# A change to a kernel

A Trainium2 kernel in raw Bass. Each change is traced through the code before it is run; then its result is given, and at the end why.

## The inputs

From the reference program:

~~~python
kernel_name = 'mk_adaln_d1_jaxref_r8_616be5'
~~~

The reference program's inputs, by name, type and shape:

~~~text
L0_attn_x: float32 [8, 512, 128]
L0_attn_Wq: float32 [128, 128]
L0_attn_Wk: float32 [128, 128]
L0_attn_Wv: float32 [128, 128]
L0_attn_Wo: float32 [128, 128]
L0_ffn_Wqkv: float32 [6, 128, 3072]
L0_ffn_q_scale: float32 [6, 64]
L0_ffn_k_scale: float32 [6, 64]
L0_ffn_Wo: float32 [6, 1024, 128]
L0_ffn_ln_g: float32 [6, 128]
L0_ffn_ln_b: float32 [6, 128]
L0_ffn_W1: float32 [6, 128, 682]
L0_ffn_b1: float32 [6, 682]
L0_ffn_W2: float32 [6, 341, 128]
L0_ffn_b2: float32 [6, 128]
L0_c: float32 [8, 128]
L0_wmod: float32 [128, 768]
~~~

## The kernel

This version passes the check below. Parts that the changes do not touch are left out, as marked.

~~~python
import concourse.bass as bass
from concourse import mybir
from contextlib import ExitStack
import math
import numpy as np
BATCH, TOKENS, DIM = 8, 512, 128
P = 128
TILES = TOKENS // P
A_HEADS = 16
A_HDIM = DIM // A_HEADS
DEPTH, HEADS, HDIM, WINDOW = 6, 16, 64, 32
INNER = HEADS * HDIM
FF = int(DIM * 4 * 2 / 3)
PAIRS = HEADS // 2
KEYS = 2 * WINDOW
# ... lines 16 to 22 left out
def constants():
    f = np.float32
    out = {"ident": np.eye(P, dtype=f)}
# ... lines 26 to 32 left out
    for g in range(4):
        for hh in range(4):
            for d in range(A_HDIM):
                src, dst = A_HDIM * (4 * g + hh) + d, 32 * hh + d
# ... lines 37 to 55 left out
    b = np.arange(KEYS)[None, :]
# ... lines 57 to 59 left out
    out["masks"] = m.astype(mybir.dt.np(mybir.dt.bfloat16))
    return out
LAST_STEP = NT + 6
def ring_order():
    out = []
    for g in range(-1, LAST_STEP + 1):
        mine = [("V0", g - 1), ("V1", g - 1), ("O0", g - 2), ("O1", g - 2), ("T0", g), ("T1", g), ("T2", g), ("T3", g),
                ("P0", g - 1), ("P1", g - 1)]
        out += [(name, k) for name, k in mine if 0 <= k < NT]
    return out
RING = {fill: i for i, fill in enumerate(ring_order())}
def program(nc, t_in, out):
    f32, f32r, bf16 = mybir.dt.float32, mybir.dt.float32r, mybir.dt.bfloat16
    ALU, ACT, AX = mybir.AluOpType, mybir.ActivationFunctionType, mybir.AxisListType
    def need(eng, sem, value):
        if not isinstance(value, int) or value > 0:
            eng.wait_ge(sem, value)
    ctx = ExitStack()
    with ctx:
        def alloc(stack):
            return (lambda n, s, d=f32: stack.enter_context(nc.sbuf_tensor(n, s, d)),
                    lambda n, s, d=f32: stack.enter_context(nc.psum_tensor(n, s, d)),
                    lambda n: stack.enter_context(nc.semaphore(n)))
        sb, _, _ = alloc(ctx)
        resT = sb("resT", [P, BATCH, TOKENS])
        ident = sb("ident", [P, P])
        masks = sb("masks", [P, 2 * KEYS + 3 * P], bf16)
        win_mask = [masks[:, KEYS:2 * KEYS]] + [masks[:, 0:KEYS]] * (TILES - 1)
        causal_mask = masks[:, 2 * KEYS:2 * KEYS + P]
        causal_keys = masks[:, 2 * KEYS + P:2 * KEYS + 2 * P]
        ident_bf = masks[:, 2 * KEYS + 2 * P:2 * KEYS + 3 * P]
        mod = sb("mod", [P, 6, BATCH])
        vecs = sb("vecs", [P, VECS, DEPTH])
        x_attended = nc.dram_tensor("x_attended", (P, BATCH * TILES, DIM), f32, kind="Internal").ap()
        part_a(nc, t_in, alloc, need, x_attended, resT, ident, masks, causal_mask, causal_keys, ident_bf, mod, vecs)
        part_b(nc, t_in, alloc, need, resT, ident, win_mask, ident_bf, vecs)
        part_c(nc, out, alloc, need, x_attended, resT, ident, mod)
CUBIC = math.sqrt(0.375)
RSQRT_PARTS = 2
RSQRT_STEPS = 1 + 4 + 3
def rsqrt(nc, dve, x, y, t, sem, base):
    first_guess(nc, x, y, sem)
    cubic(nc, dve, x, y, t, sem, base)
    newton(nc, dve, x, y, t, sem, base)
    dve.wait_ge(sem, base + RSQRT_STEPS)
def first_guess(nc, x, y, sem):
    i32, ALU = mybir.dt.int32, mybir.AluOpType
    nc.vector.tensor_scalar(y.bitcast(i32), x.bitcast(i32), -0.5, float(0x5F3759DF), ALU.mult, ALU.add).then_inc(sem, 1)
def cubic(nc, dve, x, y, t, sem, base):
    ALU = mybir.AluOpType
    dve.wait_ge(sem, base + 1)
    nc.vector.tensor_tensor(t, y, y, ALU.mult).then_inc(sem, 1)
    dve.wait_ge(sem, base + 2)
    nc.vector.scalar_tensor_tensor(t, t, CUBIC, x, ALU.mult, ALU.mult).then_inc(sem, 1)
    dve.wait_ge(sem, base + 3)
    nc.vector.scalar_tensor_tensor(t, t, -1.25 / CUBIC, t, ALU.add, ALU.mult).then_inc(sem, 1)
    dve.wait_ge(sem, base + 4)
    nc.vector.scalar_tensor_tensor(y, t, 1.875, y, ALU.add, ALU.mult).then_inc(sem, 1)
def newton(nc, dve, x, y, t, sem, base):
    ALU = mybir.AluOpType
    dve.wait_ge(sem, base + 5)
    nc.vector.tensor_tensor(t, y, y, ALU.mult).then_inc(sem, 1)
    dve.wait_ge(sem, base + 6)
# ... lines 123 to 145 stand in the diff
        mine = [("h", batch_at(s, H_AT)), ("q", batch_at(s, Q_AT)), ("qr", batch_at(s, QR_AT)),
                ("k", batch_at(s, K_AT)), ("kr", batch_at(s, KR_AT)), ("v", batch_at(s, V_AT)),
                ("stackq", group_at(s, STACKQ_AT)), ("stackk", group_at(s, STACKK_AT)),
                ("stack2", group_at(s, STACK2_AT)), ("turn", group_at(s, TURN_AT)), ("back", group_at(s, BACK_AT)),
                ("y", batch_at(s, Y_AT)), ("yt", batch_at(s, YT_AT)), ("h2", batch_at(s, H2_AT))]
        out += [(name, k) for name, k in mine if k is not None]
    return out
BY_VECTOR = ("q", "qr", "k", "kr", "turn", "back", "yt")
GEN = {fill: i for i, fill in enumerate(gen_order())}
GEN_ACT = {fill: i for i, fill in enumerate(f for f in gen_order() if f[0] not in BY_VECTOR)}
GEN_DVE = {fill: i for i, fill in enumerate(f for f in gen_order() if f[0] in BY_VECTOR)}
GEN_LIST = gen_order()
# ... lines 158 to 164 stand in the diff
def part_a(nc, t_in, alloc, need, x_attended, resT, ident, masks, causal_mask, causal_keys, ident_bf, mod, vecs):
    f32, f32r, bf16 = mybir.dt.float32, mybir.dt.float32r, mybir.dt.bfloat16
    ALU, ACT, AX = mybir.AluOpType, mybir.ActivationFunctionType, mybir.AxisListType
    ctx = ExitStack()
    with ctx:
        sb, ps, sem = alloc(ctx)
        xtok = sb("xtok", [P, BATCH * TILES, DIM])
        w_raw = sb("w_raw", [P, 4, P])
        wT = sb("wT", [P, 6, P])
        wmod = sb("wmod", [P, 6, P])
        c_row = sb("c_row", [BATCH, P])
        cT = sb("cT", [P, BATCH])
        sgn = sb("sgn", [P, 2, BATCH])
        rope = sb("rope", [P, 4, TOKENS])
        sel_raw = sb("sel_raw", [P, 20, P])
        sel = sb("sel", [P, 20, P], f32r)
        one = sb("one", [P, 1])
        rows = sb("rows", [DEPTH, 3 * P + 2 * FF])
        stats = sb("stats", [P, TILES, 6])
        mv = sb("mv", [P, TILES, 2])
        rstd = sb("rstd", [P, TILES])
        var = sb("var", [P, TILES])
        var_t = sb("var_t", [P, TILES])
        xn = sb("xn", [P, TILES, P])
        hT = sb("hT", [P, TOKENS])
        ahead_mod = sb("ahead_mod", [P, 2])
        after_mod = sb("after_mod", [P, 4])
        rot1 = sb("rot1", [P, 2, TOKENS])
        rot2 = sb("rot2", [P, 2, TOKENS])
        qk_hi = sb("qk_hi", [P, 2, 2, TOKENS], f32r)
        qk_lo = sb("qk_lo", [P, 2, 2, TOKENS], f32r)
        qG = sb("qG", [P, Q_HOMES, TOKENS], f32r)
        kG = sb("kG", [P, K_HOMES, 4, TOKENS], f32r)
        q2 = sb("q2", [P, 2, TOKENS], f32r)
        negmax = sb("negmax", [P, 2, TILES, P])
        wo_rows = sb("wo_rows", [P, 4, P])
        values = sb("values", [P, 2, TILES, A_HEADS, 32])
        probT = sb("probT", [P, 3, 4, TOKENS])
# ... lines 203 to 205 left out
        oN = sb("oN", [P, GROUPS, TOKENS])
        yT = sb("yT", [P, TOKENS])
        tm = [ps(f"tm{i}", [P, TOKENS]) for i in range(3)]
        km = [ps(f"km{i}", [P, TOKENS]) for i in range(2)]
# ... lines 210 to 214 left out
        mod_p = sem("mod_p"); mod_e = sem("mod_e"); mod_d = sem("mod_d"); sel_d = sem("sel_d")
        rot_w = sem("rot_w"); vec_e = sem("vec_e"); vec_z = sem("vec_z"); clear_d = sem("clear_d"); clear_k = sem("clear_k"); wo_p = sem("wo_p"); wo_d = sem("wo_d")
        st = sem("st"); passed = sem("passed"); rstd_d = sem("rstd_d"); nrm = sem("nrm"); ahead_d = sem("ahead_d"); after_d = sem("after_d")
        g_fill = sem("g_fill"); g_act = sem("g_act"); g_dve = sem("g_dve")
        rope_a = sem("rope_a"); hi_d = sem("hi_d"); lo_d = sem("lo_d")
        tm_full = sem("tm_full"); max_d = sem("max_d"); km_full = sem("km_full"); exp_d = sem("exp_d")
# ... lines 221 to 225 left out
        xv = t_in["L0_attn_x"].rearrange("b (t p) d -> p (b t) d", p=P)
        @block.sync
        def _(sp):
            sp.dma_start(c_row[:, :], t_in["L0_c"]).then_inc(loaded, 16)
            for i, w in enumerate(("Wq", "Wk", "Wv", "Wo")):
                sp.dma_start(w_raw[:, i, :], t_in["L0_attn_" + w]).then_inc(loaded, 16)
            sp.dma_start(ident[:, :], t_in["ident"]).then_inc(loaded, 16)
            sp.dma_start(masks[:, :], t_in["masks"]).then_inc(loaded, 16)
            sp.dma_start(wmod[:, :, :], t_in["L0_wmod"].rearrange("k (m f) -> k m f", m=6)).then_inc(loaded, 16)
            sp.dma_start(rows[:, 0:P], t_in["L0_ffn_ln_g"]).then_inc(loaded, 16)
            sp.dma_start(rows[:, P:2 * P], t_in["L0_ffn_ln_b"]).then_inc(loaded, 16)
            sp.dma_start(rows[:, 2 * P:3 * P], t_in["L0_ffn_b2"]).then_inc(loaded, 16)
            sp.dma_start(rows[:, 3 * P:], t_in["L0_ffn_b1"]).then_inc(loaded, 16)
            sp.dma_start(rope[:, :, :], t_in["a_rope"]).then_inc(loaded, 16)
            sp.dma_start(sel_raw[:, :, :], t_in["a_sel"].rearrange("p g s f -> p (g s) f")).then_inc(loaded, 16)
            sp.dma_start(one[:, :], t_in["a_one"]).then_inc(loaded, 16)
            sp.dma_start(xtok[:, :, :], xv).then_inc(x_in, 16)
            for b in range(BATCH):
                sp.wait_ge(g_dve, GEN_DVE["yt", b] + 1)
                tiles = slice(b * TILES, (b + 1) * TILES)
                sp.dma_start(x_attended[:, tiles, :], xtok[:, tiles, :]).then_inc(kept, 16)
# ... lines 247 to 251 left out
        def _(pe):
            pe.wait_ge(loaded, NLOAD)
            for i in range(4):
                nc.tensor.transpose(tm[0][:, i * P:(i + 1) * P], w_raw[:, i, :], ident[:, :])
            nc.tensor.transpose(tm[1][:, 0:BATCH], c_row[:, :], ident[0:BATCH, 0:BATCH]).then_inc(tr_w, 1)
            for i, (o, w) in enumerate(pieces):
                last = nc.tensor.transpose(tm[2][0:w, 8 * i:8 * i + DEPTH], rows[:, o:o + w],
                                           ident[0:DEPTH, 0:DEPTH])
            last.then_inc(tr_v, 1)
            pe.wait_ge(ev_w, 1)
            for g in range(4):
                last = nc.tensor.matmul(tm[0][:, g * P:(g + 1) * P], sel_raw[:, 5 * g + 4, :], wT[:, 3, :], start=True, stop=True)
            last.then_inc(wo_p, 1)
            pe.wait_ge(silu_d, 1)
            for m in range(6):
                last = nc.tensor.matmul(gen[0][:, m * BATCH:(m + 1) * BATCH], wmod[:, m, :], cT[:, :],
                                        start=True, stop=True)
            last.then_inc(mod_p, 1)
            pe.wait_ge(mod_d, 5)
            pe.wait_ge(rot_w, 4)
            pe.wait_ge(sel_d, 1)
            pe.wait_ge(vec_e, VECS)
            pe.wait_ge(wo_d, 1)
            pe.wait_ge(clear_d, 3)
            def begin(name, k):
                i = GEN[name, k]
                if i >= 2:
                    user = GEN_LIST[i - 2]
                    if user[0] in BY_VECTOR:
                        pe.wait_ge(g_dve, GEN_DVE[user] + 1)
                    else:
                        pe.wait_ge(g_act, GEN_ACT[user] + 1)
                return gen[i % 2]
            def four_turns(bank, src):
                for j in range(TILES):
                    last = nc.tensor.transpose(bank[:, j * P:(j + 1) * P], src(j), ident[:, :])
                last.then_inc(g_fill, 1)
# ... lines 289 to 299 left out
            def stack(bank, gr, c, stop):
                b, g = divmod(gr, GROUPS)
                nc.tensor.matmul(bank[:, :], sel[:, 5 * g + 2 * c, :], qk_hi[:, b % 2, c, :], start=True, stop=False)
                return nc.tensor.matmul(bank[:, :], sel[:, 5 * g + 2 * c + 1, :], qk_lo[:, b % 2, c, :], start=False, stop=stop)
            def stack_rows(name, gr, c):
                bank = begin(name, gr)
                if c == 0:
                    pe.wait_ge(lo_d, 2 * (gr // GROUPS) + 1)
                else:
                    pe.wait_ge(lo_d, 2 * (gr // GROUPS) + 2)
                stack(bank, gr, c, True).then_inc(g_fill, 1)
            def stack_with_max(gr):
                bank = begin("stack2", gr)
                stack(bank, gr, 0, False)
                pe.wait_ge(max_d, PER * (gr + 1))
                for j in range(TILES):
                    last = nc.tensor.matmul(bank[:, j * P:(j + 1) * P], negmax[:, gr % 2, j, :], ident[:, :],
                                            start=False, stop=(j == TILES - 1))
# ... lines 318 to 345 stand in the diff
                    pe.wait_ge(g_act, GEN_ACT["v", b] + 1)
                pe.sem_inc(pe_passed, 1)
                width = TOKENS - k * P
                for hh in range(4):
                    last = nc.tensor.matmul(po[32 * hh:32 * hh + 32, k * P:TOKENS], values[:, b % 2, k, 4 * g + hh, :],
                                            probT[:, (4 * gr + k) % 3, hh, 0:width], start=(k == 0), stop=True,
                                            skip_group_check=True)
                last.then_inc(w_done, 1)
            for s in A_SLOTS:
                b = batch_at(s, H_AT)
                if b is not None:
                    bank = begin("h", b)
                    pe.wait_ge(nrm, TILES * (NORMS.index(("h", b)) + 1))
                    four_turns(bank, lambda j: xn[:, j, :])
                for name, off, w in (("q", Q_AT, 0), ("qr", QR_AT, 4), ("k", K_AT, 1), ("kr", KR_AT, 5)):
                    if batch_at(s, off) is not None:
                        project(name, batch_at(s, off), w)
                if batch_at(s, V_AT) is not None:
                    value_rows(batch_at(s, V_AT))
                if group_at(s, STACKQ_AT) is not None:
                    stack_rows("stackq", group_at(s, STACKQ_AT), 0)
                if group_at(s, STACKK_AT) is not None:
                    stack_rows("stackk", group_at(s, STACKK_AT), 1)
                if group_at(s, STACK2_AT) is not None:
                    stack_with_max(group_at(s, STACK2_AT))
                gr = group_at(s, TURN_AT)
# ... lines 372 to 375 left out
                gr = group_at(s, BACK_AT)
# ... lines 377 to 380 left out
                b = batch_at(s, Y_AT)
                if b is not None:
                    bank = begin("y", b)
                    pe.wait_ge(g_dve, GEN_DVE["back", GROUPS * b + GROUPS - 1] + 1)
                    for g in range(GROUPS):
                        last = nc.tensor.matmul(bank[:, :], wo_rows[:, g, :], oN[:, g, :], start=(g == 0), stop=(g == GROUPS - 1))
                    last.then_inc(g_fill, 1)
                b = batch_at(s, YT_AT)
                if b is not None:
                    bank = begin("yt", b)
                    pe.wait_ge(g_act, GEN_ACT["y", b] + 1)
                    four_turns(bank, lambda j: yT[:, j * P:(j + 1) * P])
                b = batch_at(s, H2_AT)
                if b is not None:
                    bank = begin("h2", b)
                    pe.wait_ge(nrm, TILES * (NORMS.index(("h2", b)) + 1))
                    four_turns(bank, lambda j: xn[:, j, :])
                if 0 <= s < NU:
# ... lines 399 to 407 stand in the diff
            nc.scalar.activation(wT[:, 0:4, :], tm[0][:, :].rearrange("p (i f) -> p i f", i=4), ACT.Copy).then_inc(ev_w, 1)
            nc.scalar.activation(cT[:, :], tm[1][:, 0:BATCH], ACT.Silu).then_inc(silu_d, 1)
            act.wait_ge(loaded, NLOAD)
            nc.scalar.activation(sel[:, :, :], sel_raw[:, :, :], ACT.Copy).then_inc(sel_d, 1)
            act.wait_ge(wo_p, 1)
            nc.scalar.activation(wo_rows[:, :, :], tm[0][:, :].rearrange("p (i f) -> p i f", i=4), ACT.Copy).then_inc(wo_d, 1)
            act.wait_ge(clear_d, 3)
            def filled(name, k):
                act.wait_ge(g_fill, GEN[name, k] + 1)
                return gbank(name, k)
            for s in A_SLOTS:
                b = batch_at(s, H_AT + 1)
                if b is not None:
                    bank = filled("h", b)
                    act.wait_ge(ahead_d, b + 1)
                    nc.scalar.activation(hT[:, :], bank[:, :], ACT.Identity, bias=ahead_mod[:, 0:1],
                                         scale=ahead_mod[:, 1:2]).then_inc(g_act, 1)
                b = batch_at(s, V_AT + 1)
                if b is not None:
                    bank = filled("v", b)
                    need(act, w_done, 16 * (b - 1))
                    nc.scalar.activation(values[:, b % 2, :, :, 0:A_HDIM], bank[:, :].rearrange(
                        "p (t h d) -> p t h d", t=TILES, h=A_HEADS), ACT.Copy).then_inc(g_act, 1)
                gr = group_at(s, STACKQ_AT + 1)
                if gr is not None:
                    bank = filled("stackq", gr)
                    nc.scalar.activation(qG[:, gr % Q_HOMES, :], bank[:, :], ACT.Copy).then_inc(g_act, 1)
                for hh in range(4):
                    gr = group_at(s, STACKK_AT + 1 + hh)
                    if gr is not None:
                        bank = filled("stackk", gr)
                        if gr < K_HOMES:
                            act.wait_ge(clear_k, gr + 1)
                        r = slice(32 * hh, 32 * hh + 32)
                        last = nc.scalar.activation(kG[r, gr % K_HOMES, hh, :], bank[r, :], ACT.Identity, bias=one[r, 0:1])
                        if hh == 3:
                            last.then_inc(g_act, 1)
                gr = group_at(s, STACK2_AT + 1)
                if gr is not None:
                    bank = filled("stack2", gr)
                    nc.scalar.activation(q2[:, gr % 2, :], bank[:, :], ACT.Copy).then_inc(g_act, 1)
                b = batch_at(s, Y_AT + 1)
                if b is not None:
                    bank = filled("y", b)
                    act.wait_ge(after_d, b + 1)
                    nc.scalar.activation(yT[:, :], bank[:, :], ACT.Copy, scale=after_mod[:, 0:1]).then_inc(g_act, 1)
                b = batch_at(s, H2_AT + 1)
                if b is not None:
                    bank = filled("h2", b)
                    nc.scalar.activation(resT[:, b, :], bank[:, :], ACT.Identity, bias=after_mod[:, 1:2],
                                         scale=after_mod[:, 2:3]).then_inc(g_act, 1)
                for c, off in ((0, Q_AT + 5), (1, K_AT + 5)):
                    b = batch_at(s, off)
                    if b is not None:
                        act.wait_ge(rope_a, 2 * b + c + 1)
# ... lines 463 to 469 stand in the diff
                        act.wait_ge(g_dve, GEN_DVE["back", gr - 2] + 1)
                    nc.scalar.activation(oT[:, gr % 2, :], po[:, :], ACT.Copy).then_inc(o_out, 1)
# ... lines 472 to 484 stand in the diff
            nc.gpsimd.memset(negmax[:, :, :, :], 0.0).then_inc(clear_d, 1)
            pool.wait_ge(clear_d, 2)
            nc.gpsimd.memset(values[:, :, :, :, A_HDIM:A_HDIM + 1], 1.0).then_inc(clear_d, 1)
            for s in A_SLOTS:
                for c, off in ((0, QR_AT + 2), (1, KR_AT + 2)):
                    b = batch_at(s, off)
                    if b is not None:
                        pool.wait_ge(g_dve, GEN_DVE[("qr", "kr")[c], b] + 1)
                        nc.gpsimd.tensor_tensor(rot1[:, c, :], rot1[:, c, :], rot2[:, c, :], ALU.add).then_inc(rope_a, 1)
                for c, off in ((0, Q_AT + 6), (1, K_AT + 6)):
                    b = batch_at(s, off)
                    if b is not None:
                        pool.wait_ge(hi_d, 2 * b + c + 1)
                        nc.gpsimd.tensor_tensor(qk_lo[:, b % 2, c, :], rot1[:, c, :], qk_hi[:, b % 2, c, :].bitcast(f32),
                                                ALU.subtract).then_inc(lo_d, 1)
                gr = group_at(s, TURN_AT + 2)
                if gr is not None:
# ... lines 502 to 504 left out
                    nc.gpsimd.tensor_copy(rden_w[:, gr % 2, :, :, :], rden[:, gr % 2, :, :].rearrange(
                        "p t (h o) -> p t h o", o=1).broadcast_to([P, TILES, 4, 32])).then_inc(wide_d, 1)
        @block.vector
        def _(dve):
            nc.vector.memset(vecs[:, :, :], 0.0).then_inc(vec_z, 1)
            for g in range(K_HOMES):
                nc.vector.memset(kG[:, g, :, :].bitcast(f32), 0.0).then_inc(clear_k, 1)
# ... lines 512 to 519 left out
            for i, (o, w) in enumerate(pieces):
                nc.vector.tensor_copy(vecs[0:w, i, :], tm[2][0:w, 8 * i:8 * i + DEPTH]).then_inc(vec_e, 1)
            dve.wait_ge(mod_p, 1)
            nc.vector.tensor_copy(mod[:, :, :], gen[0][:, 0:6 * BATCH].rearrange("p (m b) -> p m b", m=6)).then_inc(mod_e, 1)
            dve.wait_ge(mod_e, 1)
            both = mod[:, 1:5:3, :]
            gates = mod[:, 2:6:3, :]
# ... lines 527 to 537 left out
            def norm(name, b, part):
                i = NORMS.index((name, b))
                base, root = 9 * i, RSQRT_STEPS * i
                if part == 0:
                    for j in range(TILES):
                        nc.vector.bn_stats(stats[:, j:j + 1, :], xtok[:, b * TILES + j:b * TILES + j + 1, :]).then_inc(st, 1)
                if part == 1:
# ... lines 545 to 551 left out
                    dve.wait_ge(st, base + 9)
                    first_guess(nc, var[:, :], rstd[:, :], rstd_d)
                if part == 2:
                    cubic(nc, dve, var[:, :], rstd[:, :], var_t[:, :], rstd_d, root)
                if part == 3:
                    newton(nc, dve, var[:, :], rstd[:, :], var_t[:, :], rstd_d, root)
                if part == 4:
                    dve.wait_ge(rstd_d, root + RSQRT_STEPS)
                    if i:
                        dve.wait_ge(g_fill, GEN[NORMS[i - 1]] + 1)
                    for j in range(TILES):
                        nc.vector.tensor_scalar(xn[:, j:j + 1, :], xtok[:, b * TILES + j:b * TILES + j + 1, :], mv[:, j, 0:1],
                                                rstd[:, j:j + 1], ALU.subtract, ALU.mult).then_inc(nrm, 1)
            def filled(name, k):
# ... lines 566 to 579 stand in the diff
                    b = batch_at(s, off + 1)
                    if b is not None:
                        bank = filled(("q", "qr", "k", "kr")[2 * c + r], b)
                        need(dve, lo_d, 2 * (b - 1) + c + 1)
                        nc.vector.tensor_tensor((rot1, rot2)[r][:, c, :], bank[:, :], rope[:, 2 * c + r, :],
                                                ALU.mult).then_inc(g_dve, 1)
                gr = group_at(s, TURN_AT + 1)
                if gr is not None:
                    bank = filled("turn", gr)
                    need(dve, wide_d, gr - 1)
                    nc.vector.reciprocal(rden[:, gr % 2, :, :], bank[:, :].rearrange(
                        "p (t h d) -> p t h d", t=TILES, h=4)[:, :, :, A_HDIM]).then_inc(g_dve, 1)
                gr = group_at(s, BACK_AT + 1)
                if gr is not None:
                    bank = filled("back", gr)
                    if gr >= GROUPS:
                        dve.wait_ge(g_fill, GEN["y", gr // GROUPS - 1] + 1)
                    nc.vector.tensor_tensor(oN[:, gr % GROUPS, :], oT[:, gr % 2, :], bank[:, :], ALU.mult).then_inc(g_dve, 1)
                b = batch_at(s, Y_AT - 1)
                if b is not None:
                    if b:
                        dve.wait_ge(g_act, GEN_ACT["h2", b - 1] + 1)
                    nc.vector.tensor_copy(after_mod[:, :].rearrange("p (m o) -> p m o", o=1),
                                          mod[:, 2:6, b:b + 1]).then_inc(after_d, 1)
                b = batch_at(s, YT_AT + 1)
                if b is not None:
                    bank = filled("yt", b)
                    xb = xtok[:, b * TILES:(b + 1) * TILES, :]
                    nc.vector.tensor_tensor(xb, bank[:, :].rearrange("p (t f) -> p t f", t=TILES), xb, ALU.add).then_inc(g_dve, 1)
# ... lines 609 to 624 stand in the diff
    ALU, ACT, AX = mybir.AluOpType, mybir.ActivationFunctionType, mybir.AxisListType
    ctx = ExitStack()
    with ctx:
        sb, ps, sem = alloc(ctx)
        w_raw = sb("wqkv_raw", [P, WCHUNK])
        w_hi = sb("wqkv_hi", [P, 2, QKV], f32r)
        w_lo = sb("wqkv_lo", [P, 2, QKV], f32r)
        wo = sb("wo", [P, PAIRS, DIM])
        w1 = sb("w1", [P, 2 * FF])
        w2 = sb("w2", [P, 3, DIM])
        vec = sb("vec", [P, VECS])
        rope0 = sb("rope0", [P, 2, TILES, 2, HDIM])
        rope = sb("rope_b", [P, 2, TILES, 2, HDIM])
# ... lines 638 to 649 left out
        prob = [sb(f"prob_b{i}", [P, PAIRS, 2, KEYS]) for i in range(2)]
# ... lines 651 to 665 left out
        scr = ps("scr", [P, 2, PAIRS, KEYS])
# ... lines 667 to 685 left out
        wqkv = t_in["L0_ffn_Wqkv"]
# ... lines 687 to 694 left out
        def seq_at(g, lag):
            n, r = divmod(g - lag, TILES)
# ... lines 697 to 704 left out
        def _(sp):
            sp.dma_start(rope0[:, :, :, :, :], t_in["b_rope"]).then_inc(consts_in, 16)
            def load_qks(layer):
                for c, name in enumerate(("L0_ffn_q_scale", "L0_ffn_k_scale")):
                    sp.dma_start(qks[:, c, :], t_in[name][layer:layer + 1, :].broadcast_to([P, HDIM])).then_inc(qks_in, 16)
            def load_wo(layer):
                sp.dma_start(wo[:, :, :], t_in["L0_ffn_Wo"][layer, :, :].rearrange("(c p) f -> p c f", p=P)).then_inc(wo_in, 16)
            def load_w1(layer):
                sp.dma_start(w1[:, :], t_in["L0_ffn_W1"][layer, :, :]).then_inc(w1_in, 16)
            def load_w2(layer):
                w2v = t_in["L0_ffn_W2"]
                sp.dma_start(w2[:, 0:2, :], w2v[layer, 0:2 * P, :].rearrange("(c p) f -> p c f", p=P)).then_inc(w2_in, 16)
                sp.dma_start(w2[0:FF - 2 * P, 2, :], w2v[layer, 2 * P:FF, :]).then_inc(w2_in, 16)
            def load_chunk(i):
                layer, s = divmod(i, BATCH)
# ... lines 720 to 729 left out
            for k in range(NT):
                n, j = divmod(k, TILES)
# ... lines 732 to 757 left out
        def _(pe):
            pe.wait_ge(zeroed, 6)
            def begin(name, k):
                i = RING[name, k]
                need(pe, ring_free, i - 1)
# ... lines 763 to 771 left out
            def project(c, k):
                q, j = divmod(k, TILES)
# ... lines 774 to 786 left out
            def values(k, b):
                q, j = divmod(k, TILES)
# ... lines 789 to 793 left out
            def transpose_qk(k, i):
                half, c = divmod(i, 2)
# ... lines 796 to 798 left out
                for p in range(4):
                    o = (4 * half + p) * P
                    last = nc.tensor.transpose(bank[:, p * P:(p + 1) * P], rc[:, k % 2, c, o:o + P], ident[:, :])
                last.then_inc(ring_full, 1)
            def mask_scores(k):
                need(pe, sub_done, k)
                for s in range(2):
                    mask = win_mask[k % TILES].rearrange("p (o k) -> p o k", o=1).broadcast_to([P, PAIRS, KEYS])
                    nc.tensor.matmul(scr[:, s, :, :], ident_bf, mask, start=True, stop=True)
            def score(k, half):
# ... lines 809 to 811 left out
                for p in range(4 * half, 4 * half + 4):
                    for b in range(2):
                        for w in range(4):
                            s = b ^ (w // 2)
                            rows = slice(64 * b, 64 * b + 64)
                            last = nc.tensor.matmul(
                                scr[32 * w:32 * w + 32, s, p, :], qT[rows, p, 32 * w:32 * w + 32],
                                kT[rows, p, j * P + 32 * w:j * P + 32 * w + KEYS],
# ... lines 820 to 822 left out
            def transpose_probs(k, i):
# ... lines 824 to 826 left out
                for p in range(4):
                    last = nc.tensor.transpose(bank[:, p * P:(p + 1) * P],
                                               prob[k % 2][:, 4 * i + p, :, :].rearrange("p s k -> p (s k)"), ident[:, :])
                last.then_inc(ring_full, 1)
            def weigh(k, half):
                if half == 0:
                    begin("O0", k)
                    begin("O1", k)
                    pe.wait_ge(ring_free, RING["P1", k] + 1)
                    pe.wait_ge(moved, (k + 1) * 7 * 16)
                banks = [ring_bank(f"O{i}", k)[:, :].rearrange("p (q k) -> p q k", q=PAIRS) for i in range(2)]
                pe.sem_inc(pe_passed, 1)
                last = [None, None]
                for p in range(4 * half, 4 * half + 4):
                    for odd in range(2):
                        for i in range(2):
                            for s in range(2):
                                b, w = s ^ i, 2 * i + odd
                                m = (1 - odd) * 2 + b - 1
                                v = vown[:, k % 2, 0, p, :] if m < 0 else vmoved[:, m, p, :]
                                last[i] = nc.tensor.matmul(
                                    banks[i][64 * b:64 * b + 64, p, 32 * odd:32 * odd + 32],
                                    v[64 * s:64 * s + 64, :], pT[64 * s:64 * s + 64, p, 32 * w:32 * w + 32],
                                    start=True, stop=True)
                if half:
                    for i in range(2):
                        last[i].then_inc(ring_full, 1)
# ... lines 854 to 872 left out
            def spread(n, g):
                pe.wait_ge(spread_done, n + 1)
                proj_emptied(0, g + 1)
                for i in range(TILES):
                    last = nc.tensor.transpose(proj_bank(0, 0)[:, i * P:(i + 1) * P], dev[:, i, :], ident[:, :])
# ... lines 878 to 890 left out
            for g in STEPS:
# ... lines 892 to 917 left out
                if tile(g - 2):
                    weigh(g - 2, 0)
                    weigh(g - 2, 1)
# ... lines 921 to 967 left out
        def _(act):
            act.wait_ge(zeroed, 6)
            def stage_hi(n, half):
                if n >= BATCH:
                    act.wait_ge(res_done, n - BATCH + 1)
                for rows, col, tok, width in stage[half]:
                    nc.scalar.activation(xa_hi[rows, col:col + width], resT[rows, n % BATCH, tok:tok + width],
                                         ACT.Copy).then_inc(x_hi_done, 1)
            def split_hi(i, src):
                layer, s = divmod(i, BATCH)
                nc.scalar.activation(w_hi[:, layer % 2, s * WCHUNK:(s + 1) * WCHUNK], src, ACT.Copy).then_inc(w_hi_done, 1)
            def empty(name, k, dst, src):
                act.wait_ge(ring_full, RING[name, k] + 1)
                nc.scalar.activation(dst, src, ACT.Copy).then_inc(ring_free, 1)
            def by_pair(name, k, q):
                return ring_bank(name, k)[:, :].rearrange("p (q k) -> p q k", q=q)
            def squares_of(c, k):
                act.wait_ge(proj_full, 2 * k + c + 1)
                need(act, ss_done, 2 * k + c - 1)
                nc.scalar.activation(squares[:, c, :], proj[c][:, :], ACT.Square).then_inc(sq_done, 1)
            def qk_out(k, i):
                half, c = divmod(i, 2)
# ... lines 990 to 992 left out
            def values_out(k, b):
                if b == 0:
                    need(act, moved, k * 7 * 16)
# ... lines 996 to 998 left out
            def attention_out(k, i):
                n, j = divmod(k, TILES)
                if i == 0 and j % 2 == 0:
                    need(act, attn_full, 2 * (n - 1) + j // 2 + 1)
# ... lines 1003 to 1011 left out
            for g in STEPS:
# ... lines 1013 to 1054 left out
                if seq_at(g, 5) is not None:
                    n = seq_at(g, 5)
                    act.wait_ge(attn_added, 2 * n + 2)
                    need(act, centred, n)
                    nc.scalar.activation(xs[0:64, :], resT[0:64, n % BATCH, :], ACT.Copy).then_inc(xs_done, 1)
                    nc.scalar.activation(xs[64:P, 1:TOKENS], resT[64:P, n % BATCH, 0:TOKENS - 1], ACT.Copy).then_inc(xs_done, 1)
# ... lines 1061 to 1064 left out
                if tile(g):
                    act.wait_ge(sub_done, g + 1)
                    pr = prob[g % 2][:, :, :, :]
                    nc.scalar.activation(pr, pr, ACT.Exp).then_inc(exp_done, 1)
# ... lines 1069 to 1072 left out
        def _(pool):
# ... lines 1074 to 1080 left out
            def split_lo(i, src):
                layer, s = divmod(i, BATCH)
# ... lines 1083 to 1086 left out
            def load_vec(layer):
                nc.gpsimd.tensor_copy(vec[:, :], vecs[:, :, layer]).then_inc(vec_done, 1)
            def stage_lo(n, half):
                count = 4 * n + 2 * half
                for i, (rows, col, tok, width) in enumerate(stage[half]):
                    pool.wait_ge(x_hi_done, count + i + 1)
                    need(pool, x_lo_done, count + i)
                    nc.gpsimd.tensor_tensor(xa_lo[rows, col:col + width], resT[rows, n % BATCH, tok:tok + width],
                                            xa_hi[rows, col:col + width].bitcast(f32), ALU.subtract).then_inc(x_lo_done, 1)
                pool.wait_ge(x_lo_done, count + 2)
            def make_rope(half, n):
                tiles = slice(2 * half, 2 * half + 2)
                need(pool, turned_done, n * 8 - 4 + 4 * half)
                pool.wait_ge(qks_in, 32 * (n // BATCH + 1))
                nc.gpsimd.tensor_tensor(rope[:, 0, tiles, :, :], rope0[:, 0, tiles, :, :],
                                        qks[:, :, :].rearrange("p (o c) d -> p o c d", o=1).broadcast_to([P, 2, 2, HDIM]), ALU.mult).then_inc(rope_done, 1)
                for s in range(2):
                    h, o = slice(32 * s, 32 * s + 32), slice(32 - 32 * s, 64 - 32 * s)
                    nc.gpsimd.tensor_tensor(rope[:, 1, tiles, :, h], rope0[:, 1, tiles, :, h],
                                            qks[:, :, o].rearrange("p (o c) d -> p o c d", o=1).broadcast_to([P, 2, 2, HDIM // 2]), ALU.mult).then_inc(rope_done, 1)
# ... lines 1107 to 1109 left out
            def scale_heads(c, k):
# ... lines 1111 to 1113 left out
                nc.gpsimd.tensor_tensor(dst, dst, rnorm[:, k % 2, c * HEADS:(c + 1) * HEADS].rearrange(
                    "p (h o) -> p h o", o=1).broadcast_to([P, HEADS, HDIM]), ALU.mult).then_inc(unit_done, 1)
# ... lines 1116 to 1118 left out
            for t in range(-1, LAST_STEP + 1):
# ... lines 1120 to 1134 left out
                if seq_at(t, 10) is not None:
                    n = seq_at(t, 10)
                    pool.wait_ge(ffn_read, n + 1)
                    nc.gpsimd.tensor_tensor(resT[:, n % BATCH, :], xc[:, :], resT[:, n % BATCH, :], ALU.add).then_inc(res_done, 1)
# ... lines 1139 to 1142 left out
                if tile(t - 1):
# ... lines 1144 to 1146 left out
                    nc.gpsimd.tensor_tensor(
                        pr, pr, rinv[:, :, :].rearrange("p q (s o) -> p q s o", o=1).broadcast_to([P, PAIRS, 2, KEYS]),
                        ALU.mult).then_inc(prob_done, 1)
        @block.vector
        def _(dve):
            dve.wait_ge(zeroed, 6)
            dve.wait_ge(consts_in, 16)
            def turns_of(c, k):
                n, j = divmod(k, TILES)
# ... lines 1156 to 1160 left out
                need(dve, unit_done, u - 3)
                nc.vector.tensor_tensor(
                    rc[:, k % 2, c, :].rearrange("p (h d) -> p h d", h=HEADS),
                    proj[c][:, :].rearrange("p (h d) -> p h d", h=HEADS),
                    rope[:, 0, j, c:c + 1, :].broadcast_to([P, HEADS, HDIM]), ALU.mult).then_inc(straight_done, 1)
                need(dve, add_done, u - 1)
                tab = rope[:, 1, j, c, :].rearrange("p (o s d) -> p o s d", o=1, s=2)
                nc.vector.tensor_tensor(rs[:, c, :].rearrange("p (h s d) -> p h s d", h=HEADS, s=2), src[:, :, ::-1, :],
                                        tab.broadcast_to([P, HEADS, 2, HDIM // 2]), ALU.mult).then_inc(turned_done, 1)
            def square_sums(c, k):
                dve.wait_ge(sq_done, 2 * k + c + 1)
                if c == 0:
                    need(dve, rn_done, k * RSQRT_STEPS)
                nc.vector.tensor_reduce(sums[:, c * HEADS:(c + 1) * HEADS],
                                        squares[:, c, :].rearrange("p (h d) -> p h d", h=HEADS),
                                        AX.X, ALU.add).then_inc(ss_done, 1)
            def norms_of(k, m):
# ... lines 1178 to 1188 left out
                if tile(k):
                    dve.wait_ge(clamp_done, k + 1)
                    need(dve, unit_done, 2 * k - 2)
                rsqrt(nc, dve, sums[:, lo:hi], rnorm[:, k % 2, lo:hi], rtmp[:, lo:hi], rn_done, i * RSQRT_STEPS)
            def widen_deviation(k):
                nc.vector.tensor_copy(dev, rnorm[:, k % 2, 2 * HEADS:].rearrange("p (t o) -> p t o", o=1)
                                      .broadcast_to([P, TILES, P])).then_inc(spread_done, 1)
            def add_attention(n, half):
                cols = HALVES[half]
                dve.wait_ge(attn_full, 2 * n + half + 1)
                nc.vector.tensor_tensor(resT[:, n % BATCH, cols], proj_bank(0, 1 - half)[:, cols], resT[:, n % BATCH, cols],
# ... lines 1200 to 1207 left out
            for g in STEPS:
# ... lines 1209 to 1212 left out
                if tile(g):
                    dve.wait_ge(scr_full, g + 1)
                    nc.vector.tensor_reduce(rmax[:, :, :], scr[:, :, :, :], AX.X, ALU.max).then_inc(max_done, 1)
                    dve.wait_ge(max_done, g + 1)
                    nc.vector.tensor_tensor(
                        prob[g % 2][:, :, :, :].rearrange("p q s k -> p s q k"), scr[:, :, :, :],
                        rmax[:, :, :].rearrange("p s (q o) -> p s q o", o=1).broadcast_to([P, 2, PAIRS, KEYS]),
# ... lines 1220 to 1230 left out
                if tile(g):
                    dve.wait_ge(exp_done, g + 1)
                    nc.vector.tensor_reduce(rsum[:, :, :], prob[g % 2][:, :, :, :], AX.X, ALU.add).then_inc(sum_done, 1)
                if seq_at(g, 2) is not None:
                    add_attention(seq_at(g, 2), 0)
                if tile(g):
                    dve.wait_ge(sum_done, g + 1)
                    need(dve, prob_done, g)
                    nc.vector.reciprocal(rinv[:, :, :], rsum[:, :, :]).then_inc(inv_done, 1)
                if seq_at(g, 5) is not None:
                    n = seq_at(g, 5)
                    dve.wait_ge(mean_full, n + 1)
                    need(dve, res_done, n)
# ... lines 1244 to 1252 left out
def part_c(nc, out, alloc, need, x_attended, resT, ident, mod):
# ... lines 1254 to 1256 left out
    with ctx:
        sb, ps, sem = alloc(ctx)
# ... lines 1259 to 1264 left out
        def _(act):
            for b in range(BATCH):
                nc.scalar.activation(resT[:, b, :], resT[:, b, :], ACT.Copy, scale=mod[:, 5, b:b + 1]).then_inc(scaled, 1)
        @block.tensor
        def _(pe):
            for b in range(BATCH):
                pe.wait_ge(scaled, b + 1)
                need(pe, added, b - 1)
                for j in range(TILES):
                    last = nc.tensor.transpose(yt[b % 2][:, j * P:(j + 1) * P], resT[:, b, j * P:(j + 1) * P], ident[:, :])
# ... lines 1275 to 1283 left out
        def _(sp):
            for b in range(BATCH):
                tiles = slice(b * TILES, (b + 1) * TILES)
                sp.dma_start(xtok[:, tiles, :], x_attended[:, tiles, :]).then_inc(x_back, 16)
# ... lines 1288 to 1310 left out
~~~

## The check

Each version is built for the chip and then run in the instruction-level simulator with its race detector on. The run must end, and the outputs must be finite and agree with the reference within bounds. A version can fail by a data race, a semaphore race, a deadlock, NaN or inf, wrong values, a read of memory that it has not written, or a refusal by the build. The simulator fills memory that was never written with NaN and refuses most reads of bytes that still belong to an earlier tile. The race detector takes semaphore waits and drains, with what follows from them, as order. Queue order serves between TensorE's matmuls and transposes, except in the row-tile case below; on another engine it does not order a compute instruction's write after an earlier compute instruction's read, whatever the distance. It also counts as data races, when nothing orders them, two engines on one PSUM bank and 32-partition quadrant, reads included; two matmuls from different row tiles of one tiling mode into one bank and quadrant; and two Pool instructions in which different Q7 cores both read or both write the same 16 partitions, the cores being counted from each operand's start partition. A wait on an engine's compute instruction covers its earlier compute instructions. Most reads of SBUF or PSUM bytes last written under another tensor's name are refused, padding included.

## Change 1, to the kernel above

~~~diff
--- before.py
+++ after.py
@@ -123,23 +123,27 @@
     nc.vector.scalar_tensor_tensor(t, t, -0.5, x, ALU.mult, ALU.mult).then_inc(sem, 1)
     dve.wait_ge(sem, base + 7)
     nc.vector.scalar_tensor_tensor(y, t, 1.5, y, ALU.add, ALU.mult).then_inc(sem, 1)
-UNITS = A_HEADS * TILES
 GROUPS = A_HEADS // 4
+ROWS = [(0, 0, 4), (1, 0, 2), (1, 2, 2)] + [(j, hh, 1) for j in (2, 3) for hh in range(4)]
+KEYED = [(k, hh, 1) for k in (0, 1) for hh in range(4)] + [(2, 0, 2), (2, 2, 2), (3, 0, 4)]
+ENDS = [4, 8, 10, 11]
+PER = len(ROWS)
+UNITS = GROUPS * PER
 NU = BATCH * UNITS
 NG = BATCH * GROUPS
-PER = 4 * TILES
-LAG = PER + 8
-A_SLOTS = range(-66, NU + 64)
+LAG = PER + 5
+A_SLOTS = range(-48, NU + 48)
 def batch_at(s, off):
     b, r = divmod(s - off, UNITS)
     return b if r == 0 and 0 <= b < BATCH else None
 def group_at(s, off):
     g, r = divmod(s - off, PER)
     return g if r == 0 and 0 <= g < NG else None
-H_AT, Q_AT, QR_AT, K_AT, KR_AT, V_AT = -53, -49, -47, -45, -43, -35
-STACKQ_AT, STACKK_AT, STACK2_AT, TURN_AT, BACK_AT = -11, -9, 18, 46, 52
+H_AT, Q_AT, QR_AT, K_AT, KR_AT, V_AT = -37, -34, -32, -31, -29, -24
+STACKQ_AT, STACKK_AT, STACK2_AT, TURN_AT, BACK_AT = -8, -6, 13, 31, 36
+WEIGH_AFTER = 1
 Q_HOMES, K_HOMES = 2, 3
-Y_AT, YT_AT, H2_AT = 107, 111, 122
+Y_AT, YT_AT, H2_AT = 74, 77, 87
 def gen_order():
     out = []
     for s in A_SLOTS:
@@ -158,7 +162,7 @@
 def norm_order():
     out = []
     for s in A_SLOTS:
-        mine = [("h", batch_at(s, -66)), ("h2", batch_at(s, 113))]
+        mine = [("h", batch_at(s, -48)), ("h2", batch_at(s, 79))]
         out += [(name, b) for name, b in mine if b is not None]
     return out
 NORMS = norm_order()
@@ -318,28 +322,33 @@
                 last.then_inc(g_fill, 1)
             def scores(u):
                 gr, i = divmod(u, PER)
-                j, hh = divmod(i, 4)
+                j, hh, n = ROWS[i]
                 if i == 0:
                     pe.wait_ge(g_act, GEN_ACT["stackk", gr] + 1)
                 need(pe, max_d, u - 2)
                 pe.sem_inc(pe_passed, 1)
-                bank, width = tm[u % 3], (j + 1) * P
-                nc.tensor.matmul(bank[:, 0:width], qG[:, gr % Q_HOMES, j * P:width], kG[:, gr % K_HOMES, hh, 0:width], start=True, stop=False)
-                nc.tensor.matmul(bank[:, j * P:width], ident_bf, causal_mask, start=False, stop=True).then_inc(tm_full, 1)
+                width = (j + 1) * P
+                bank = tm[u % 3][:, 0:n * width].rearrange("p (h w) -> p h w", h=n)
+                nc.tensor.matmul(bank, qG[:, gr % Q_HOMES, j * P:width], kG[:, gr % K_HOMES, hh:hh + n, 0:width], start=True, stop=False)
+                nc.tensor.matmul(bank[:, :, j * P:width], ident_bf, causal_mask.rearrange("p (o k) -> p o k", o=1).broadcast_to(
+                    [P, n, P]), start=False, stop=True).then_inc(tm_full, 1)
             def scores_by_key(u):
                 gr, i = divmod(u, PER)
-                k, hh = divmod(i, 4)
+                k, hh, n = KEYED[i]
                 if i == 0:
                     pe.wait_ge(g_act, GEN_ACT["stack2", gr] + 1)
                 need(pe, exp_d, u - 1)
                 pe.sem_inc(pe_passed, 1)
-                bank, width = km[u % 2], TOKENS - k * P
-                nc.tensor.matmul(bank[:, 0:width], kG[:, gr % K_HOMES, hh, k * P:(k + 1) * P], q2[:, gr % 2, k * P:TOKENS],
-                                 start=True, stop=False)
-                nc.tensor.matmul(bank[:, 0:P], ident_bf, causal_keys, start=False, stop=True).then_inc(km_full, 1)
+                width = TOKENS - k * P
+                bank = km[u % 2][:, 0:n * width].rearrange("p (h w) -> p h w", h=n)
+                for m in range(n):
+                    nc.tensor.matmul(bank[:, m, :], kG[:, gr % K_HOMES, hh + m, k * P:(k + 1) * P], q2[:, gr % 2, k * P:TOKENS],
+                                     start=(m == 0), stop=False)
+                nc.tensor.matmul(bank[:, :, 0:P], ident_bf, causal_keys.rearrange("p (o k) -> p o k", o=1).broadcast_to(
+                    [P, n, P]), start=False, stop=True).then_inc(km_full, 1)
             def weigh(gr, k):
                 b, g = divmod(gr, GROUPS)
-                pe.wait_ge(exp_d, PER * gr + 4 * k + 4)
+                pe.wait_ge(exp_d, PER * gr + ENDS[k])
                 if k == 0:
                     need(pe, o_out, gr)
                 if k == 0 and g == 0:
@@ -399,9 +408,10 @@
                     scores(s)
                 if 0 <= s - LAG < NU:
                     scores_by_key(s - LAG)
-                gr, i = divmod(s - LAG - 6, PER)
-                if i % 4 == 0 and 0 <= gr < NG:
-                    weigh(gr, i // 4)
+                for k in range(TILES):
+                    gr = group_at(s, LAG + ENDS[k] + WEIGH_AFTER)
+                    if gr is not None:
+                        weigh(gr, k)
         @block.scalar
         def _(act):
             act.wait_ge(tr_w, 1)
@@ -463,7 +473,7 @@
                         if b >= 2:
                             act.wait_ge(g_fill, GEN["stack2", GROUPS * (b - 1) - 1] + 1)
                         nc.scalar.activation(qk_hi[:, b % 2, c, :], rot1[:, c, :], ACT.Copy).then_inc(hi_d, 1)
-                gr = group_at(s, LAG + 19)
+                gr = group_at(s, LAG + PER + WEIGH_AFTER + 1)
                 if gr is not None:
                     act.wait_ge(w_done, 4 * gr + 4)
                     if gr >= 2:
@@ -472,13 +482,13 @@
                 u = s - LAG
                 if 0 <= u < NU:
                     gr, i = divmod(u, PER)
-                    k, hh = divmod(i, 4)
+                    k, hh, n = KEYED[i]
                     if hh == 0:
                         need(act, w_done, 4 * gr + k - 2)
                     act.wait_ge(km_full, u + 1)
                     width = TOKENS - k * P
-                    nc.scalar.activation(probT[:, (4 * gr + k) % 3, hh, 0:width], km[u % 2][:, 0:width],
-                                         ACT.Exp).then_inc(exp_d, 1)
+                    nc.scalar.activation(probT[:, (4 * gr + k) % 3, hh:hh + n, 0:width],
+                                         km[u % 2][:, 0:n * width].rearrange("p (h w) -> p h w", h=n), ACT.Exp).then_inc(exp_d, 1)
         @block.gpsimd
         def _(pool):
             nc.gpsimd.memset(values[:, :, :, :, :], 0.0).then_inc(clear_d, 1)
@@ -566,14 +576,14 @@
                 dve.wait_ge(g_fill, GEN[name, k] + 1)
                 return gbank(name, k)
             for s in A_SLOTS:
-                b = batch_at(s, -63)
+                b = batch_at(s, -46)
                 if b is not None:
                     if b:
                         dve.wait_ge(g_act, GEN_ACT["h", b - 1] + 1)
                     nc.vector.tensor_copy(ahead_mod[:, :].rearrange("p (m o) -> p m o", o=1),
                                           mod[:, 0:2, b:b + 1]).then_inc(ahead_d, 1)
                 for part in range(5):
-                    b = batch_at(s, -66 + 2 * part)
+                    b = batch_at(s, -48 + 2 * part)
                     if b is not None:
                         norm("h", b, part)
                 for c, r, off in ((0, 0, Q_AT), (0, 1, QR_AT), (1, 0, K_AT), (1, 1, KR_AT)):
@@ -609,16 +619,18 @@
                     dve.wait_ge(g_dve, GEN_DVE["yt", b] + 1)
                     dve.sem_inc(passed, 1)
                 for part in range(5):
-                    b = batch_at(s, 113 + part)
+                    b = batch_at(s, 79 + part)
                     if b is not None:
                         norm("h2", b, part)
                 if 0 <= s < NU:
                     gr, i = divmod(s, PER)
-                    j, hh = divmod(i, 4)
+                    j, hh, n = ROWS[i]
                     if i == 0 and gr >= 2:
                         dve.wait_ge(g_fill, GEN["stack2", gr - 2] + 1)
                     dve.wait_ge(tm_full, s + 1)
-                    nc.vector.tensor_reduce(negmax[:, gr % 2, j, 32 * hh:32 * hh + 1], tm[s % 3][:, 0:(j + 1) * P], AX.X, ALU.max,
+                    width = (j + 1) * P
+                    nc.vector.tensor_reduce(negmax[:, gr % 2, j, 32 * hh:32 * (hh + n):32],
+                                            tm[s % 3][:, 0:n * width].rearrange("p (h w) -> p h w", h=n), AX.X, ALU.max,
                                             negate=True).then_inc(max_d, 1)
 def part_b(nc, t_in, alloc, need, resT, ident, win_mask, ident_bf, vecs):
     f32, f32r, bf16 = mybir.dt.float32, mybir.dt.float32r, mybir.dt.bfloat16
~~~

### Trace

1. The diff, hunk by hunk.
 - Constants: `PER` 16→11, `UNITS` 64→44, `LAG` 24→16, new `ROWS`, `KEYED`, `ENDS`; every `*_AT` offset moves.
 - `norm_order`: offsets -48 and 79.
 - PE `scores`: `tm[u % 3]` holds n heads; the mask is broadcast. `scores_by_key`: `km[u % 2]` holds n heads, `start=(m == 0)`.
 - `weigh`: waits `exp_d` at `ENDS[k]`; it runs at `LAG + ENDS[k] + 1`.
 - Act: the `oT` slot becomes `LAG + PER + 2`; exp covers n heads into `probT`.
 - DVE: norm slots; the maximum goes to a strided `negmax`.

2. Shapes. `ROWS`: 4×128, 2×256, 1×384 and 1×512 fp32 columns, each at most 512, so one bank. `KEYED`: 512, 384, 2×256, 4×128. `negmax[..., 32*hh:32*(hh+n):32]` gives 4 elements for (0,0,4), 2 for (1,2,2) (64, 96), 1 for hh=3; the reduce of [P,n,w] over X gives [P,n]. All fit.

3. Is `start=(m == 0)` safe with two or four heads in one bank? The first matmul clears the bits of the whole bank, as the Trainium skill's PSUM page states, so head 1's columns find clear bits and are overwritten; the mask then adds. The m loop writes disjoint columns, and every matmul uses all 128 rows. The values are right. Whether the group check objects is not printed.

4. `exp_d` and `probT`. Units per k end at 4, 8, 10, 11, which equals `ENDS`. `hh == 0` occurs once per k, so `need(act, w_done, 4 * gr + k - 2)` precedes each reuse of a third of `probT`. For k=0 of gr+1 (act slot 27+11gr), weigh k=1 of gr was issued at 25+11gr. No cycle there.

5. `kG`, three homes. The last reader of gr-3 is `scores_by_key` at slot 11(gr-3)+26 = 11gr-7; the `stackk` fill is at 11gr-6, later on PE, and act waits on that fill. `qG`: last reader 11gr-12 against a fill at 11gr-8. `q2`: 11gr+4 against 11gr+13. `values`: batch b-2's last weigh is at 44b-27 and the act write at 44b-23. These close.

6. Gen fills, modulo 11: stack2 2, stackq and back 3, stackk 5, turn 9. Modulo 44: h 7, q 10, qr 12, k 13, kr 15, v 20, y 30, yt 33, h2 43. Same-slot pairs keep the order of `gen_order` on PE.

7. `GEN_ACT` numbers act's emptyings by fill order, so `g_act` must be incremented in that order. Is it? Most fills are emptied one slot later. `stackk` is different: its four pieces run at `STACKK_AT + 1 + hh`, and only `if hh == 3: last.then_inc(g_act, 1)` increments, four slots after the fill. Any act-emptied fill placed one or two slots after `stackk` increments first; one placed three after lands in the same act slot, where position in the loop decides.
 - Before: stackk 7 mod 16, increment in slot 11. h is filled at 11 and emptied at 12; h2 is filled at 10 and emptied at 11, after the `stackk` pieces in the loop. The order held.
 - Now: y is at 8 mod 11, emptied at 9, after the `stackk` piece in the loop: good. v is filled at 20; the `stackk` of slot 16 increments in 20 and v in 21: good. h2 at 43 (stackk 38, increment 42): good. h is at 7 mod 11, two after stackk: suspect.

8. Numbers for h. Batch 1: stackk gr=1 fills at 5, pieces in act slots 6, 7, 8, 9; h fills at -37+44 = 7 and is emptied at `H_AT + 1` = 8, first in the act loop body. Its `g_act` increment therefore comes before stackk's in slot 9. `GEN_ACT["stackk", 1]` < `GEN_ACT["h", 1]`, so a wait for stackk's count is met by h's increment, with two pieces still to read the bank.

9. Who relies on that count? `begin` waits for `GEN_LIST[i - 2]`. In batch 1 no turn exists at slot 9 (turn starts at 31), so the next fill is q at 10. The body of `project` is left out; a wait on `hT` there would use h's higher count, which stackk's late increment supplies. Batch 1 stays undecided.

10. Batch 2. stackk gr=5 fills at -6+55 = 49, pieces in act slots 50 to 53. h b=2 fills at -37+88 = 51 and is emptied at 52. turn gr=2 fills at 31+22 = 53. Other fills from 49 to 53: stack2 is at 46 and 57, stackq and back at 47 and 58, k at 57, y first at 74. There are none, so the sequence is stackk 5, h 2, turn 2, and turn takes the same `gen[i % 2]` bank as stackk 5.

11. `begin("turn", 2)` runs `pe.wait_ge(g_act, GEN_ACT[user] + 1)` with user stackk 5. By slot 52 every earlier act-emptied fill has counted once, so h's increment reaches that value. Act still has to issue piece hh=2 (slot 52, after h in the loop) and hh=3 (slot 53), both reading `bank[r, :]`.

12. Does another line order them? turn's remaining lines (372 to 375) are left out; its data is `oT`, written at act slot 29+22 = 51, so waiting on that `o_out` covers only slot 51. PE's `scores_by_key(36)` in slot 52 needs `exp_d` 35, the exp of act slot 50. The weigh in slot 50 needs exps up to slot 48. `scores` waits on `max_d`, from DVE; DVE's `stack2` and `tm_full` waits are on PE fills. Nothing printed carries act's slot 53 to PE before turn. So PE writes the bank while ScalarE may be reading rows 64 to 127 of it: unordered, and a bank × quadrant conflict too. It repeats for batches 3 to 7, with stackk at 93 and so on.

13. Could it count as a semaphore race? All `g_act` increments come from one engine in a fixed order, so the wait has one definite meeting increment; it is merely the wrong one. Could it hang? A wait for h's count is satisfied once stackk's increment follows, and the stackk pieces need nothing later from PE. No cycle follows.

14. Remaining places. DVE empties all its fills at +1, so `g_dve` keeps order. `max_d` 11(gr+1) is reached at DVE slot 11gr+10, before stack2 at 11gr+13. `negmax` is guarded by stack2 gr-2.

15. Weighing. The regrouped arithmetic looks sound; the new offsets let h be emptied before stackk's last piece, so `g_act` no longer identifies stackk's emptying. The expected first failure is the turn transposes writing a gen bank that ScalarE has not finished reading, reported as a data race. Wrong values could follow but would be met later.

Verdict before the run: it fails with a data race (chance of passing: 7 in 100).

### Result

The version failed with a data race.

~~~text
PsumBankConflict: PSUM bank conflict (core 0): PE WRITE(gen1) and the earlier Activation READ(gen1) both use PSUM bank 7, partitions 64-95, and nothing orders them: the earlier instruction is Activation instruction #85 and engine PE is only synchronized with Activation instructions through #84.
Prior Instruction I-5357 : ACT Activation wait:S[g_fill]>=32 out=[dt.float32r@kG_set+398336:[[6144, 32], [1, 512]]] in=[dt.float32@gen1_set+32768:[[512, 32], [1, 512]], dt.float32@one_set+64:[[1, 32], [1, 1]], 1, 0] func=ActivationFunctionType.Identity 
Current Instruction I-724 :  PE Matmult wait:S[o_out]>=3 out=[dt.float32@gen1_set:[[512, 128], [1, 128]]] in=[dt.float32@ident_set:[[128, 128], [1, 128]], dt.float32@oT_set:[[1024, 128], [1, 128]]] start_tensor_calc=True stop_tensor_calc=True is_transpose=True tile_size=(128, 128) tile_position=(0, 0) 
~~~

## Trying a fix

Steps 10 to 12 found this. The PE transpose with `S[o_out]>=3` is `turn` 2 in `gen1`; Activation instruction #85, partitions 64-95, is `stackk` 5's piece hh=2. While `h` fills after `stackk`, emptying `h` must follow `stackk`'s last piece for `g_act` to count in fill order, which `H_AT` -35 supplies without changing fill order.

~~~diff
--- before.py
+++ after.py
@@ -140,5 +140,5 @@
     g, r = divmod(s - off, PER)
     return g if r == 0 and 0 <= g < NG else None
-H_AT, Q_AT, QR_AT, K_AT, KR_AT, V_AT = -37, -34, -32, -31, -29, -24
+H_AT, Q_AT, QR_AT, K_AT, KR_AT, V_AT = -35, -34, -32, -31, -29, -24
 STACKQ_AT, STACKK_AT, STACK2_AT, TURN_AT, BACK_AT = -8, -6, 13, 31, 36
 WEIGH_AFTER = 1
~~~

Modulo 11, `h` now fills at 9 and empties at 10, after `stackk`'s increment at 9. In the shared slot `h` still precedes `turn`, so banks keep their order. PE's `q` meets `h`'s emptying in slot 10, but ScalarE needs only PE slot 9 for it, so no cycle follows. The other printed emptyings keep their order. The remaining risk is a fault in left-out lines or in the grouped-head matmuls. Chance of passing: 88 in 100.

The patched version passed the check.

The run confirms that emptying `h` after `stackk`'s last piece removes the reported conflict; the patched version was not run on a chip. It is a cure, keeps the fill order and needs no new wait. It gives up slack: `h` is emptied in `q`'s slot instead of two slots earlier. That `q` waits for it in batches 0 and 1 rests on the left-out `project`. The printed lines show no other emptying that counts out of fill order.

## Why change 1 failed

The deciding rule, that two engines on one PSUM bank and quadrant need an order, is in the check's text. The Trainium skill's PSUM page says the chip does not arbitrate: colliding reads mostly return wrong data. The outputs on a chip could therefore be wrong; this was not run on one. In the earlier passing kernel `stackk` counted in slot 11 modulo 16 and `h` was emptied in 12.

The trace in hindsight. Steps 7, 8, 10 and 11 decided it and hold. Step 9 left batch 1 open because the body of `project` is left out; the first report being at `turn` 2 suggests that `q` was ordered there, likely by a wait for `h`. Step 12 rested partly on the left-out `turn` lines, and the message settles that point.

To carry over. When slot offsets move in a kernel whose waits use a shared count indexed by fill order, check that the consumer still increments in that order, above all for a fill emptied in pieces over several slots with one increment on the last piece.
